# Renaming of the weight-magnitude path (semaphores, row view, helper, tensor names) and the reordering of one step table

A Trainium2 kernel in raw Bass, reviewed for correctness before it was run.

## The reference

~~~python
import numpy as np
import jax
import jax.numpy as jnp
def _softmax(x, axis=-1):
    return jax.nn.softmax(x, axis=axis)
def _gelu(x):
    return jax.nn.gelu(x, approximate=True)
def _silu(x):
    return jax.nn.silu(x)
def _sigmoid(x):
    return jax.nn.sigmoid(x)
def _layernorm(x, axis=-1, eps=1e-05):
    m = jnp.mean(x, axis=axis, keepdims=True)
    v = jnp.var(x, axis=axis, keepdims=True)
    return (x - m) / jnp.sqrt(v + eps)
def _scatter_add(tgt, idx, src, axis=0):
    return tgt.at[idx].add(src)
def _segment_sum(src, seg, n):
    return jax.ops.segment_sum(src, seg, n)
kernel_name = 'mk_sandwich_d1_jaxref_r4_057d17'
def setup_inputs(seed: int=0):
    np.random.seed(seed)
    _w = jnp.asarray
    def _L0_attn_setup():
        import jax, jax.numpy as jnp
        import numpy as np
        K_FACTOR = 0.5
        key = jax.random.key(seed)
        k1, k2, k3, k4 = jax.random.split(key, 4)
        B, S, H, I = (1, 512, 1024, 2752)
        x = jax.random.normal(k1, (B, S, H), dtype=jnp.float32)
        w_gate = jax.random.normal(k2, (I, H), dtype=jnp.float32) * 0.02
        w_up = jax.random.normal(k3, (I, H), dtype=jnp.float32) * 0.02
        w_down = jax.random.normal(k4, (H, I), dtype=jnp.float32) * 0.02
        return {'x': x, 'w_gate': w_gate, 'w_up': w_up, 'w_down': w_down}
    _L0_attn_in = _L0_attn_setup()
    def _L0_ffn_setup():
        import jax, jax.numpy as jnp
        import numpy as np
        GROUP = 64
        def dequantize(W_q, scale, zero):
            out, half = W_q.shape
            hi = W_q >> 4 & 15
            lo = W_q & 15
            w = jnp.stack([hi, lo], axis=-1).reshape(out, half * 2).astype(scale.dtype)
            w = w.reshape(out, -1, GROUP)
            w = (w - zero[:, :, None]) * scale[:, :, None]
            return w.reshape(out, half * 2)
        key = jax.random.key(seed)
        ks = jax.random.split(key, 10)
        hidden, inter = (1024, 2752)
        B, S = (4, 256)
        x = jax.random.normal(ks[0], (B, S, hidden), dtype=jnp.float32)
        gate_Wq = jax.random.randint(ks[1], (inter, hidden // 2), 0, 64, dtype=jnp.int32)
        up_Wq = jax.random.randint(ks[2], (inter, hidden // 2), 0, 64, dtype=jnp.int32)
        down_Wq = jax.random.randint(ks[3], (hidden, inter // 2), 0, 64, dtype=jnp.int32)
        gate_scale = jax.random.uniform(ks[4], (inter, hidden // GROUP)) * 0.01 + 0.0001
        gate_zero = jax.random.uniform(ks[5], (inter, hidden // GROUP)) * 15.0
        up_scale = jax.random.uniform(ks[6], (inter, hidden // GROUP)) * 0.01 + 0.0001
        up_zero = jax.random.uniform(ks[7], (inter, hidden // GROUP)) * 15.0
        down_scale = jax.random.uniform(ks[8], (hidden, inter // GROUP)) * 0.01 + 0.0001
        down_zero = jax.random.uniform(ks[9], (hidden, inter // GROUP)) * 15.0
        return {'x': x, 'gate_Wq': gate_Wq, 'up_Wq': up_Wq, 'down_Wq': down_Wq, 'gate_scale': gate_scale, 'gate_zero': gate_zero, 'up_scale': up_scale, 'up_zero': up_zero, 'down_scale': down_scale, 'down_zero': down_zero}
    _L0_ffn_in = _L0_ffn_setup()
    _d = {'L0_attn_x': _L0_attn_in['x'], 'L0_attn_w_gate': _L0_attn_in['w_gate'], 'L0_attn_w_up': _L0_attn_in['w_up'], 'L0_attn_w_down': _L0_attn_in['w_down'], 'L0_ffn_gate_Wq': _L0_ffn_in['gate_Wq'], 'L0_ffn_up_Wq': _L0_ffn_in['up_Wq'], 'L0_ffn_down_Wq': _L0_ffn_in['down_Wq'], 'L0_ffn_gate_scale': _L0_ffn_in['gate_scale'], 'L0_ffn_gate_zero': _L0_ffn_in['gate_zero'], 'L0_ffn_up_scale': _L0_ffn_in['up_scale'], 'L0_ffn_up_zero': _L0_ffn_in['up_zero'], 'L0_ffn_down_scale': _L0_ffn_in['down_scale'], 'L0_ffn_down_zero': _L0_ffn_in['down_zero']}
    _x0 = _d['L0_attn_x']
    _d['L0_attn_x'] = jax.random.normal(jax.random.fold_in(jax.random.key(seed), 1), (1, 2048, 1024), dtype=_x0.dtype)
    del _x0
    return _d
def reference(L0_attn_x, L0_attn_w_gate, L0_attn_w_up, L0_attn_w_down, L0_ffn_gate_Wq, L0_ffn_up_Wq, L0_ffn_down_Wq, L0_ffn_gate_scale, L0_ffn_gate_zero, L0_ffn_up_scale, L0_ffn_up_zero, L0_ffn_down_scale, L0_ffn_down_zero):
    def _L0_attn_ref(x, w_gate, w_up, w_down):
        import jax, jax.numpy as jnp
        import numpy as np
        K_FACTOR = 0.5
        s = jax.nn.silu(jnp.einsum('bsh,ih->bsi', x, w_gate))
        B, S, I = s.shape
        k = int(K_FACTOR * I)
        _, idx = jax.lax.top_k(-jnp.abs(s), k)
        flat = s.reshape(B * S, I)
        rows = jnp.arange(B * S)[:, None]
        flat = flat.at[rows, idx.reshape(B * S, k)].set(0.0)
        s = flat.reshape(B, S, I)
        s = s * jnp.einsum('bsh,ih->bsi', x, w_up)
        return jnp.einsum('bsi,hi->bsh', s, w_down)
    def _L0_ffn_ref(x, gate_Wq, up_Wq, down_Wq, gate_scale, gate_zero, up_scale, up_zero, down_scale, down_zero):
        import jax, jax.numpy as jnp
        import numpy as np
        GROUP = 64
        def dequantize(W_q, scale, zero):
            out, half = W_q.shape
            hi = W_q >> 4 & 15
            lo = W_q & 15
            w = jnp.stack([hi, lo], axis=-1).reshape(out, half * 2).astype(scale.dtype)
            w = w.reshape(out, -1, GROUP)
            w = (w - zero[:, :, None]) * scale[:, :, None]
            return w.reshape(out, half * 2)
        Wg = dequantize(gate_Wq, gate_scale, gate_zero)
        Wu = dequantize(up_Wq, up_scale, up_zero)
        Wd = dequantize(down_Wq, down_scale, down_zero)
        g = jnp.einsum('bsh,ih->bsi', x, Wg)
        u = jnp.einsum('bsh,ih->bsi', x, Wu)
        h = jax.nn.silu(g) * u
        return jnp.einsum('bsi,hi->bsh', h, Wd)
    x = L0_attn_x
    x = x + _layernorm(_L0_attn_ref(_layernorm(x, axis=-1), L0_attn_w_gate, L0_attn_w_up, L0_attn_w_down), axis=-1)
    x = x + _layernorm(_L0_ffn_ref(_layernorm(x, axis=-1), L0_ffn_gate_Wq, L0_ffn_up_Wq, L0_ffn_down_Wq, L0_ffn_gate_scale, L0_ffn_gate_zero, L0_ffn_up_scale, L0_ffn_up_zero, L0_ffn_down_scale, L0_ffn_down_zero), axis=-1)
    return x
_drawn_inputs = setup_inputs
def setup_inputs(seed=0):
    import zlib
    import numpy as np
    out = dict(_drawn_inputs(seed))
    spreads = {}
    factors = {}
    for name, (base, spread) in spreads.items():
        noise = np.random.default_rng([zlib.crc32(name.encode()), seed]).standard_normal(out[name].shape)
        drawn = base * np.exp(spread * noise) if base else spread * noise
        out[name] = jnp.asarray(drawn.astype(out[name].dtype))
    for name, factor in factors.items():
        out[name] = (out[name] * factor).astype(out[name].dtype)
    return out
~~~

## The kernel before

This version passed the check below.

Parts that the change does not touch are left out, as marked.

~~~python
from contextlib import ExitStack
import concourse.bass as bass
from concourse import mybir
FP32 = mybir.dt.float32
FP16 = mybir.dt.float16
INT32 = mybir.dt.int32
INT16 = mybir.dt.int16
BF16 = mybir.dt.bfloat16
U8 = mybir.dt.uint8
ALU = mybir.AluOpType
ACT = mybir.ActivationFunctionType
AX = mybir.AxisListType
RMAX = bass.bass_isa.ReduceOp.max
P = 128
TOKENS, D, I, GROUP = 2048, 1024, 2752, 64
NT = TOKENS // P
KB = D // P
NCH = 8
CW = I // NCH
JB = (I // 2 + P - 1) // P
IB = 2 * JB
PL = I // 2 - (JB - 1) * P
NU, UW = 8, D // 8
GU, DU = 2 * KB * CW, 2 * IB * UW
BT = 4
NB = NT // BT
DROPPED = I // 2
EPS = 1e-5
TOP = 2.0 ** 14
H_TOP = 2.0 ** 15
XS = 2.0 ** 10
TINY = 2.0 ** -100
EXP_BITS, ABS_BITS = 0x7F800000, 0x7FFFFFFF
NBITS = 31
AG, BG, BU, BD, AU, AD = range(6)
TPARTS = (8, 8, IB - 16)
UP_STEPS = (2, 3, 3, 3)
SUMS_AT = ((0, 3), (1, 0), (2, 1), (2, 3))
TOP_STEPS = NBITS - 16
SLOTS = 3 * sum(UP_STEPS)
DOWN_A_STEPS = ((0, 0, 1, 2), (2, 2, 2, 2), (2, 2, 2, 2), (0, 0, 0, 0))
GATE_STEPS = ((0, 0, 0, 1), (1, 1, 1, 1), (1, 1, 1, 1), (1, 1, 1, 0)) + ((0,) * 4,) * 4
UP_B_STEPS = ((1,) * 4,) * 7 + ((0,) * 4,)
DOWN_B_STEPS_AT = ((0, 3), (1, 0), (1, 1))
class Steps:
    def __init__(self, sem):
        self.sem, self.base, self.n = sem, 0, 0
    def add(self, instruction, by=1):
        instruction.then_inc(self.sem, by)
        self.n += by
        return self.base + self.n
    def enter(self, i, per):
        kept = (self.base, self.n, per)
        self.base, self.n = i * per + (self.base + self.n), 0
        return kept
    def leave(self, kept, rounds):
        base, n, per = kept
        assert self.n == per, (self.n, per)
        self.base, self.n = base, n + rounds * per
def build(nc, x_in, wg_a, wu_a, wd_a, qg, qu, qd, sg, zg, su, zu, sd, zd, out):
    ctx = ExitStack()
    with ctx:
        def sb(name, shape, dt):
            return ctx.enter_context(nc.sbuf_tensor(name, shape, dt))
        def sem(name):
            return ctx.enter_context(nc.semaphore(name))
        def sems(name, n):
            return [sem(f"{name}{j}") for j in range(n)]
        def dram(name, shape, dt):
            return nc.dram_tensor(name, shape, dt, kind="Internal").ap()
        s_dram = dram("s_dram", (NT, P, I), FP32)
        m_dram = dram("m_dram", (NT, P, I), FP32)
        u_dram = dram("u_dram", (NT, P, I), FP32)
        x1_dram = dram("x1_dram", (NT, P, D), FP32)
        first_dram = dram("first_dram", (6 + BT, P, 1), FP32)
        wd_dram = [dram(f"wd{n}_dram", (NU, P, DU), FP16) for n in range(2)]
        wgu_dram = [dram(f"wgu{n}_dram", (NCH, P, GU), FP16) for n in range(2)]
        TR = sb("transposed", [P, NT * 2 * KB * P], FP16)
        W = sb("weights", [P, 2, 2 * DU], FP16)
        S = sb("rows", [P, BT, IB * P], FP32)
        A = sb("search_rows", [P, 3 * I + 64], FP32)
        JUNK = sb("junk", [P, 2, IB * P], U8)
        Y = sb("y_rows", [P, BT, D], FP32)
        ident = sb("ident", [P, P], FP32)
        bitf = sb("bit_values", [P, SLOTS], FP32)
        bitn = sb("next_bits", [P, SLOTS], INT32)
        mx = sb("maxima", [P, 24 + 6], FP32)
        gmx = sb("global_maxima", [P, 6], FP32)
        mul = sb("scales", [P, 6], FP32)
        un = sb("unscales", [P, 6], FP32)
        st = sb("stats", [P, BT, 12], FP32)
        mv = sb("mean_var", [P, BT, 2], FP32)
        rs = sb("rstd", [P, BT], FP32)
        rx = sb("rstd_scaled", [P, BT], FP32)
        half = sb("minus_half", [P, BT], FP32)
        cand = sb("candidates", [P, 2], INT32)
        flip = sb("flips", [P, 2], INT32)
        cnt = sb("counts", [P, 2], FP32)
        fin = sb("ranks_dropped", [P, 4], FP32)
        hsum = sb("h_sums", [P, BT, NCH + 1], FP32)
        hs = sb("h_scales", [P, 2, BT], FP32)
        inv = sb("h_unscales", [P, 2, BT], FP32)
        PS = ctx.enter_context(nc.psum_tensor("psum", [P, 8, 512], FP32))
        xT_a = TR[:, :].rearrange("p (t h k m) -> p t h k m", t=NT, h=2, k=KB)
        HB, XB = BT * 2 * IB * P, BT * 2 * KB * P
        hT = TR[:, 0:HB].rearrange("p (t h k m) -> p t h k m", t=BT, h=2, k=IB)
        junk_b = TR[:, 0:NCH * BT * CW].rearrange("p (c t n) -> p c t n", c=NCH, t=BT)
        xT_b = TR[:, HB:HB + XB].rearrange("p (t h k m) -> p t h k m", t=BT, h=2, k=KB)
        x1_row = TR[:, HB + XB:HB + XB + 2 * D].bitcast(FP32)
        a_row = [A[:, k * I:(k + 1) * I] for k in range(3)]
        upper = a_row[2][:, 0:I // 2].bitcast(BF16)
        upper_junk = a_row[2][:, I // 2:I].bitcast(BF16)
        m_row = A[:, 2 * I:2 * I + IB * UW]
        x_half = [A[:, n * BT * D:(n + 1) * BT * D].rearrange("p (t n) -> p t n", t=BT) for n in range(2)]
        x_place = [x_half[0], x_half[1], Y[:, :, :], x_half[0]]
        wa = W[:, :, :].rearrange("p s n -> p (s n)")[:, 0:4 * GU].rearrange("p (c h n) -> p c h n", c=4, h=2)
        w_down = [W[:, s, :].rearrange("p (u h k n) -> p u h k n", u=2, h=2, k=IB) for s in range(2)]
        w_f32 = W[:, :, :].rearrange("p s n -> p (s n)").bitcast(FP32)
        ZW = JB * UW
        bounds_in = [(w_f32[:, (2 * n) * ZW:(2 * n + 1) * ZW], w_f32[:, (2 * n + 1) * ZW:(2 * n + 2) * ZW])
                     for n in range(3)]
        def w_gu(slot, part):
            return W[:, slot, part * GU:(part + 1) * GU].rearrange("p (h k n) -> p h k n", h=2, k=KB)
        def tp(slot, n):
            return PS[:, 2 * slot:2 * slot + 2, :].rearrange("p b n -> p (b n)")[:, 0:n * P]
        def raw(slot, n):
            return S[:, slot, 0:n]
        def flat(ap):
            return ap.rearrange("p k m -> p (k m)")
        stage = [Y[:, 2 * g:2 * g + 2, :].rearrange("p a n -> p (a n)")[:, 0:BT * CW]
                 .rearrange("p (u n) -> p u n", u=BT) for g in range(2)]
        BOUNDS = ((zg, sg, P, CW), (zu, su, P, CW), (zd, sd, 4 * NU, ZW))
        UNITS = ((qg, zg, sg, KB, CW, BG), (qu, zu, su, KB, CW, BU), (qd, zd, sd, 32, ZW, BD))
        ident_ready = sem("ident_ready")
        zs_full, x_full = sem("zs_full"), sems("x_full", 4)
        max_full = sems("max_full", 4)
        max_next = sem("max_next")
        max_read = sem("max_read")
        maxima_ready, global_ready = sem("maxima_ready"), sem("global_ready")
        scales_ready = sem("scales_ready")
        var_ready, rstd_ready = sem("var_ready"), sem("rstd_ready")
        xs_ready = sem("xs_ready")
        tp_done = sems("tp_done", 2)
        hi_done = sems("hi_done", 2)
        lo_done = sems("lo_done", 2)
        chunk_full = sem("chunk_full")
        split_hi, split_lo = sem("split_hi"), sem("split_lo")
        unit_full, unit_zs = sem("unit_full"), sem("unit_zs")
        w_ready = sem("w_ready")
        u_hi, u_lo = sem("unit_hi"), sem("unit_lo")
        u_stored = sem("unit_stored")
        mm_done = sems("mm_done", BT)
        bank_free = sems("bank_free", BT)
        stored = sems("stored", 2)
        s_full = sems("s_full", 2)
        cand_ready = sems("cand_ready", 2)
        act_count = sem("act_count")
        kill_ready, s_again = sem("kill_ready"), sem("s_again")
        m_ready, m_stored = sem("masked_ready"), sems("masked_stored", 2)
        m_full = sem("masked_full")
        us_ready = sem("us_ready")
        su_ready, sum_ready = sem("su_ready"), sem("sum_ready")
        h_ready = sem("h_ready")
        row_full = sems("row_full", BT)
        x1_full = sem("x1_full")
        w_full = sems("w_full", 2)
        x1_ready, x1_stored = sem("x1_ready"), sem("x1_stored")
        hb_ready = sem("hb_ready")
        out_ready, out_stored = sem("out_ready"), sems("out_stored", BT)
        dve_steps, pool_steps = sem("dve_steps"), sem("pool_steps")
        passed = {e.engine: sem(f"passed{n}") for n, e in
# ... lines 172 to 175 left out
        G_BLOCKS, G_PER = 2 * NCH * NB, 4 + NCH + NCH + 4
        G_GATE, G_UP, G_DOWN = 4, 4 + NCH, 4 + 2 * NCH
        T_BLOCKS, T_PER = (NT + 6) // 2, (3 * BT + BT + 3 * BT) // 2
        T_X, T_H = 6, 6 + BT
        T_A = (T_H + 3 * BT, T_H + 3 * BT + 3, 0, 3)
# ... lines 181 to 187 left out
            with engine.Fori(0, 3) as i:
                body(i, True)
            body(3, False)
        def for_blocks(engine, body):
            with engine.Fori(0, NB - 1) as b:
                body(b, True)
            body(NB - 1, False)
        @block.sync
        def _(sp):
            def x_batch(n):
                if n == 3:
                    for s in range(2):
                        sp.wait_ge(tp_done[s], 2)
                sp.dma_start(x_place[n], x_in[BT * n:BT * (n + 1)].rearrange("t p n -> p t n"))\
                    .then_inc(x_full[n], 16)
            def chunk_in(j):
                if j >= 4:
                    sp.wait_ge(max_read, j - 3)
                sp.dma_start(raw(j % 4, KB * CW), wg_a[(j + 4) % 8]).then_inc(max_full[j % 4], 16)
            x_batch(0)
            x_batch(1)
            chunk_in(0)
            chunk_in(1)
            x_batch(2)
            chunk_in(2)
            for n, (z, s, rows, cols) in enumerate(BOUNDS):
                for dst, src in zip(bounds_in[n], (z, s)):
                    sp.dma_start(dst[0:rows, 0:cols], src.rearrange("c g n -> (c g) n")).then_inc(zs_full, 16)
            chunk_in(3)
            x_batch(3)
            for j in range(4, 8):
                chunk_in(j)
            for s in range(2):
                sp.wait_ge(tp_done[s], NT // 2)
            sp.wait_ge(split_lo, 4)
            def chunk(i, ph):
                src, off = (wg_a, 4) if ph == 0 else (wu_a, 4 * (ph - 1))
                sp.wait_ge(split_lo, i + 4 * (ph + 1))
                alone(sp)
                sp.dma_start(raw(0, KB * CW), src[i + off]).then_inc(chunk_full, 16)
            def unit(n, src, c, width, zeros_scales=None):
                sp.wait_ge(w_ready if zeros_scales else u_lo, n + 1)
                alone(sp)
                dst = raw(1, width).bitcast(INT32) if zeros_scales else raw(1, width)
                sp.dma_start(dst, src[c]).then_inc(unit_full, 16)
                if zeros_scales:
                    z, s, rep, cols = zeros_scales
                    for k, a in ((0, z), (1, s)):
                        sp.dma_start(a_row[k][:, 0:cols], a[c].unsqueeze(1).to_broadcast([P // rep, rep, cols]))\
                            .then_inc(unit_zs, 16)
            def for_maximum(i, ph, k):
                src, n = (wu_a, KB * CW) if ph == 0 else (wd_a, IB * UW)
                sp.wait_ge(max_read, i * 2 + (8 * (ph + 1) + k))
                alone(sp)
                sp.dma_start(m_row[:, 0:n], src[i * 2 + k]).then_inc(max_next, 16)
            for ph in range(2):
                with sp.Fori(0, 4) as i:
                    chunk(i, ph)
                    for k, (q, z, s, rep, cols, _) in enumerate(UNITS):
                        unit(i * 3 + (12 * ph + k), q, i + 4 * ph, q.shape[-1], (z, s, rep, cols))
                        if k != 2:
                            for_maximum(i, ph, k)
            def search_rows(first, first_stored=None):
                for k in range(2):
                    if first_stored is not None:
                        sp.wait_ge(m_stored[k], first_stored)
                        alone(sp)
                    sp.dma_start(a_row[k], s_dram[first + k]).then_inc(s_full[k], 16)
            def again(first, k):
                sp.wait_ge(kill_ready, first + (k + 1))
                alone(sp)
                sp.dma_start(a_row[2], s_dram[first + k]).then_inc(s_again, 16)
            def mask_rows(first):
                for k in range(2):
                    again(first, k)
            for s in range(2):
                sp.wait_ge(stored[s], 16 * (NCH * NB // 2 + 1))
            sp.wait_ge(u_lo, 25)
            sp.wait_ge(max_read, 24)
            sp.wait_ge(split_lo, 12)
            search_rows(0)
            with sp.Fori(0, 4) as i:
                chunk(i, 2)
                unit(i + 24, wd_a, i, IB * UW)
            mask_rows(0)
            search_rows(2, 16 * 2)
            with sp.Fori(0, 4) as i:
                unit(i + 28, wd_a, i + 4, IB * UW)
            again(2, 0)
            def masked_row(b, k):
                sp.wait_ge(m_stored[k], b * 16 + 48)
                alone(sp)
                if k:
                    sp.wait_ge(su_ready, b * BT + (BT + 1))
                else:
                    sp.wait_ge(m_ready, b * BT + (BT + (3 if isinstance(b, int) else 2)))
                alone(sp)
                sp.dma_start(a_row[2], m_dram[b * BT + (BT + k)]).then_inc(m_full, 16)
            def load_weights(b, *ns):
                for n in ns:
# ... lines 288 to 290 left out
                    alone(sp)
                    src = wd_dram[n % 16 // 12] if n % 16 < 4 or n % 16 >= 12 else wgu_dram[(n - 4) // 4]
                    size = src.shape[-1]
                    sp.dma_start(W[:, n % 2, 0:2 * size].rearrange("p (u n) -> p u n", u=2),
                                 src[2 * (n % 4):2 * (n % 4) + 2].rearrange("u p n -> p u n"))\
                        .then_inc(w_full[n % 2], 16)
            masked_row(-1, 0)
# ... lines 298 to 309 left out
            def blocks(b, search):
                def weights(*ns):
                    load_weights(b, *ns)
                first = b * BT + BT
                weights(1)
                if search:
                    sp.wait_ge(su_ready, first)
                    alone(sp)
                    search_rows(first)
                for t in range(BT):
                    g = T_A[t] + 2
# ... lines 321 to 324 left out
                if search:
                    mask_rows(first)
                weights(8)
                if search:
                    search_rows(first + 2, b * 16 + 48)
                weights(9, 10, 11, 12, 13)
                if search:
# ... lines 332 to 334 left out
                    for t in range(BT):
                        g = T_H + 3 * t + 2
                        sp.wait_ge(tp_done[g % 2], use(b, g) + 1)
                        alone(sp)
                        sp.dma_start(S[:, t, 0:I], u_dram[first + t]).then_inc(row_full[t], 16)
                        if t == 1:
                            masked_row(b, 1)
                    sp.wait_ge(su_ready, first + 2)
                    alone(sp)
                    sp.dma_start(a_row[2], s_dram[first + 2]).then_inc(s_again, 16)
                weights(14)
                if search:
                    sp.wait_ge(us_ready, b * 2 + 1)
                    alone(sp)
                    sp.dma_start(a_row[2], s_dram[first + 3]).then_inc(s_again, 16)
                weights(15)
                if search:
# ... lines 352 to 356 left out
                    alone(sp)
                    sp.dma_start(x1_row, x1_dram[b * BT + t]).then_inc(x1_full, 16)
            for_blocks(sp, blocks)
        @block.gpsimd
        def _(pool):
            nc.gpsimd.memset(ident[:, :], 0.0).then_inc(pool_steps, 1)
            nc.gpsimd.memset(half[:, :], -0.5).then_inc(pool_steps, 1)
            pool.wait_ge(pool_steps, 2)
            nc.gpsimd.affine_select(out=ident[:, :], in_=ident[:, :], compare_op=ALU.not_equal, fill=1.0, base=0,
                                    pattern=[[-1, P]], channel_multiplier=1).then_inc(ident_ready, 1)
            pool.wait_ge(ident_ready, 1)
            for n, done in enumerate((u_stored, *stored, *m_stored, x1_stored, *out_stored)):
                pool.dma_start(first_dram[n], ident[:, 0:1]).then_inc(done, 16)
            def rstd(n, cols):
                pool.wait_ge(var_ready, n + 1)
                nc.gpsimd.tensor_tensor(rs[:, cols], mv[:, cols, 1], half[:, cols], ALU.pow).then_inc(rstd_ready, 1)
            def over_partitions(n, cols):
                pool.wait_ge(maxima_ready, n)
                nc.gpsimd.partition_all_reduce(gmx[:, cols], mx[:, 24 + cols.start:24 + cols.stop], P, RMAX)\
                    .then_inc(global_ready, 1)
            for n in range(4):
                rstd(n, slice(0, BT))
            over_partitions(1, slice(0, 4))
            def stage_out(ph, i, tq):
                dst, c = s_dram if ph < 2 else u_dram, i + 4 * (ph % 2)
                pool.wait_ge(bank_free[BT - 1], i * 4 + (16 * ph + tq + 2))
                alone(pool)
                pool.dma_start(dst[BT * tq:BT * (tq + 1)].rearrange("t p (c n) -> p t c n", c=NCH)[:, :, c, :],
                               stage[tq % 2]).then_inc(stored[tq % 2], 16)
            def unit_out(n, dst):
                pool.wait_ge(u_lo, n + 2)
                alone(pool)
                pool.dma_start(dst, raw(2, dst.shape[-1] // 2).bitcast(FP16)).then_inc(u_stored, 16)
            def masked_out(tile, k):
                pool.wait_ge(m_ready, tile + 1)
                alone(pool)
                pool.dma_start(m_dram[tile], a_row[k]).then_inc(m_stored[k], 16)
            for ph in range(2):
                with pool.Fori(0, 4) as i:
                    for tq in range(4):
                        stage_out(ph, i, tq)
# ... lines 398 to 400 left out
            for ph in range(2, 4):
                def up_round(i, search):
                    for tq in range(4):
# ... lines 404 to 406 left out
                        if not search and tq >= 2 and ph == 2:
                            masked_out(2 * (ph - 2) + (tq - 2), tq - 2)
                rounds(pool, up_round)
            def blocks(b, search):
                n = b * (3 * BT) + 4
                for t in range(BT):
                    rstd(n + 2 * t, slice(t, t + 1))
                    pool.wait_ge(x1_ready, b * BT + (t + 1))
                    alone(pool)
                    pool.dma_start(x1_dram[b * BT + t], Y[:, t, :]).then_inc(x1_stored, 16)
                    rstd(n + (2 * t + 1), slice(t, t + 1))
                if search:
                    for k in range(2):
                        masked_out(b * BT + (BT + k), k)
                for t in range(BT):
                    rstd(n + (2 * BT + t), slice(t, t + 1))
                    pool.wait_ge(out_ready, b * BT + (t + 2))
                    alone(pool)
                    pool.dma_start(out[b * BT + t], Y[:, t, :]).then_inc(out_stored[t], 16)
            for_blocks(pool, blocks)
            for t in range(BT):
                pool.wait_ge(out_stored[t], 16 * (NB + 1))
        @block.scalar
        def _(act):
            for u in range(BT):
                act.sem_inc(bank_free[u], 1)
            def high(slot, n_use, dst, n):
                act.wait_ge(tp_done[slot], n_use + 1)
                nc.scalar.activation(dst, tp(slot, n), ACT.Copy).then_inc(hi_done[slot], 1)
            def x_high(n):
                for t in range(BT * n, BT * (n + 1)):
                    high(t % 2, t // 2, flat(xT_a[:, t, 0, :, :]), KB)
            def split_high(place, src, m):
                nc.scalar.activation(wa[:, place, 0, :], src, ACT.Copy, scale=mul[:, m:m + 1]).then_inc(split_hi, 1)
            def magnitudes(at, src):
                nc.scalar.activation(JUNK[:, 1, 0:src.shape[-1]], src, ACT.Abs, accum_out=mx[:, at])\
                    .then_inc(max_read, 1)
            for j in range(8):
                if j:
                    act.wait_ge(max_read, j)
                act.wait_ge(max_full[j % 4], 16 * (j // 4 + 1))
                magnitudes(slice(j, j + 1), raw(j % 4, KB * CW))
                if j in (1, 3, 5):
                    x_high((1, 3, 5).index(j))
            act.wait_ge(scales_ready, 1)
            for j in range(4):
                act.wait_ge(max_full[j], 32)
                split_high(j, raw(j, KB * CW), AG)
                if j == 0:
                    x_high(3)
            def count(b, pair, j, summed=None):
                if summed is not None:
                    act.wait_ge(sum_ready, summed)
                act.wait_ge(cand_ready[0], pair_base(b, pair, NBITS + 1, SLOTS + 1) + j + 1)
                nc.scalar.activation(JUNK[:, 1, 0:I], a_row[0], ACT.Sign, scale=-1.0,
                                     bias=cand[:, 0:1].bitcast(FP32), accum_out=cnt[:, 0:1]).then_inc(act_count, 1)
            def evacuate(ph, i, tq, u):
                m = AG if ph < 2 else AU
                if u == 0:
                    act.wait_ge(stored[tq % 2], i * 32 + (16 * (8 * ph + tq // 2 + 1)))
                act.wait_ge(mm_done[u], i * 4 + (16 * ph + tq + 1))
                nc.scalar.activation(stage[tq % 2][:, u, :], PS[:, 4 + u, 0:CW], ACT.Silu if ph < 2 else ACT.Copy,
                                     scale=un[:, m:m + 1]).then_inc(bank_free[u], 1)
            def unit_high(n, width, src, mi):
                act.wait_ge(u_stored, n * 16 + 16)
                nc.scalar.activation(raw(2, width).bitcast(FP16)[:, 0:width], src, ACT.Copy,
                                     scale=mul[:, mi:mi + 1]).then_inc(u_hi, 1)
            def next_chunk(ph, i):
                act.wait_ge(chunk_full, i * 16 + (64 * ph + 16))
                alone(act)
                split_high(i, raw(0, KB * CW), AG if ph == 0 else AU)
            for ph in range(2):
                with act.Fori(0, 4) as i:
                    for tq in range(4):
                        for u in range(BT):
                            evacuate(ph, i, tq, u)
                        if tq < 3:
                            n, mi = i * 3 + (12 * ph + tq), UNITS[tq][-1]
                            width = KB * CW if mi != BD else IB * UW
                            act.wait_ge(w_ready, n + 2)
                            unit_high(n, width, raw(3, width), mi)
                        if tq < 2:
                            act.wait_ge(max_next, i * 32 + (128 * ph + 16 * (tq + 1)))
                            act.wait_ge(max_read, i * 2 + (8 * (ph + 1) + tq))
                            alone(act)
                            magnitudes(bass.ds(i * 2 + (8 * (ph + 1) + tq), 1),
                                       m_row[:, 0:KB * CW if ph == 0 else IB * UW])
                    if ph == 1:
                        act.wait_ge(scales_ready, 2)
                    next_chunk(ph, i)
            def sum_of(b, t):
                if not isinstance(b, int) and t < 2:
                    act.wait_ge(act_count, pair_base(b, 1, NBITS, SLOTS) + (NBITS - 2 + t))
                elif t:
                    act.wait_ge(sum_ready, (b + 1) * (BT * NCH + BT) + t)
                act.wait_ge(su_ready, b * BT + (BT + t + 1))
                nc.scalar.activation(JUNK[:, 1, 0:I], S[:, t, 0:I], ACT.Abs, accum_out=hsum[:, t, 0:1])\
                    .then_inc(sum_ready, 1)
            def h_high(b, g0, t):
                for part, n in enumerate(TPARTS):
                    g = g0 + part
                    high(g % 2, use(b, g), flat(hT[:, t, 0, 8 * part:8 * part + n, :]), n)
            act.wait_ge(scales_ready, 3)
            for ph in range(2, 4):
                def up_round(i, search):
                    for tq in range(4):
# ... lines 513 to 519 left out
                        if tq == 1:
                            n = i + (24 + 4 * (ph - 2))
                            act.wait_ge(unit_full, n * 16 + 16)
                            unit_high(n, IB * UW, raw(1, IB * UW), AD)
                    if ph == 2:
                        next_chunk(ph, i)
# ... lines 526 to 532 left out
            def blocks(b, search):
                def x_high_b(t):
                    high(t % 2, use(b, T_X + t), flat(xT_b[:, t, 0, :, :]), KB)
                def y_rows(g0, layer, c, t):
                    if layer == 0 and c == 0:
                        act.wait_ge(out_stored[t], b * 16 + 16)
                    act.wait_ge(mm_done[t], group(b, g0 + c) + 1)
                    nc.scalar.activation(Y[:, t, 2 * UW * c:2 * UW * (c + 1)], PS[:, 4 + t, 0:2 * UW], ACT.Copy,
                                         scale=inv[:, layer, t:t + 1]).then_inc(bank_free[t], 1)
                def silu(c, t):
# ... lines 543 to 577 left out
                for c in range(4):
                    for t in range(BT):
# ... lines 580 to 582 left out
                        if search and (c, t) in DOWN_B_STEPS_AT:
                            n = DOWN_B_STEPS_AT.index((c, t))
                            count(b, 1, j, (b + 1) * (BT * NCH + BT) + n if n else None)
                            j += 1
                        if search and (c, t) in SUMS_AT:
                            sum_of(b, SUMS_AT.index((c, t)))
                        if search and c == 3 and 1 <= t <= 2:
                            h_high(b, T_A[t - 1], t - 1)
            for_blocks(act, blocks)
        @block.vector
        def _(dve):
            step = Steps(dve_steps)
            def then(ins, apart=False):
                dve.wait_ge(dve_steps, step.add(ins))
                if apart:
                    alone(dve)
            dve.sem_inc(u_lo, 1)
            dve.sem_inc(w_ready, 1)
            dve.sem_inc(lo_done[0], 1)
            dve.sem_inc(lo_done[1], 1)
            dve.sem_inc(out_ready, 1)
            for j in range(SLOTS):
                nc.vector.memset(bitf[:, j:j + 1], float(2 ** (NBITS - 1 - j)) if j < NBITS else 0.0)
                nc.vector.memset(bitn[:, j:j + 1], 2 ** (NBITS - 2 - j) if j < NBITS - 1 else 0)
            nc.vector.memset(hsum[:, :, :], TINY)
            then(nc.vector.memset(mx[:, 24:30], 0.0))
            def scales(n, first, matrix, cols, x_cols):
                dve.wait_ge(max_read, first + 8)
                nc.vector.tensor_reduce(out=mx[:, 24 + matrix:25 + matrix], in_=mx[:, first:first + 8], op=ALU.max,
                                        axis=AX.X).then_inc(maxima_ready, 1)
                dve.wait_ge(global_ready, n)
                g = gmx[:, cols]
                then(nc.vector.tensor_scalar(g, g, TINY, None, ALU.max))
                then(nc.vector.tensor_scalar(g.bitcast(INT32), g.bitcast(INT32), EXP_BITS, None, ALU.bitwise_and))
                then(nc.vector.reciprocal(mul[:, cols], g))
                then(nc.vector.tensor_scalar(un[:, cols], g, 1.0 / TOP, None, ALU.mult))
                if x_cols:
                    then(nc.vector.tensor_scalar(un[:, x_cols], un[:, x_cols], 1.0 / XS, None, ALU.mult))
                nc.vector.tensor_scalar(mul[:, cols], mul[:, cols], TOP, None, ALU.mult).then_inc(scales_ready, 1)
                dve.wait_ge(scales_ready, n)
            def statistics(rows, t):
                h = D // 2
                nc.vector.bn_stats(st[:, t, 0:6], rows[:, 0:h])
                return nc.vector.bn_stats(st[:, t, 6:12], rows[:, h:D])
            def low(slot, n_use, dst, hi, n):
                dve.wait_ge(hi_done[slot], n_use + 1)
                nc.vector.tensor_tensor(dst, tp(slot, n), hi, ALU.subtract).then_inc(lo_done[slot], 1)
# ... lines 630 to 644 left out
            def x_low(n):
                for t in range(BT * n, BT * (n + 1)):
                    low(t % 2, t // 2, flat(xT_a[:, t, 1, :, :]), flat(xT_a[:, t, 0, :, :]), KB)
            def split_low(n, place, src, m):
                dve.wait_ge(split_hi, n + 1)
                nc.vector.scalar_tensor_tensor(out=wa[:, place, 1, :], in0=src, scalar=mul[:, m:m + 1],
                                               in1=wa[:, place, 0, :], op0=ALU.mult, op1=ALU.subtract)\
                    .then_inc(split_lo, 1)
# ... lines 653 to 658 left out
            for n, (_, _, rows, cols) in enumerate(BOUNDS):
# ... lines 660 to 662 left out
                at = 24 + (BG, BU, BD)[n]
                then(nc.vector.tensor_reduce(out=mx[0:rows, at:at + 1], in_=z, op=ALU.max, axis=AX.X,
                                             apply_absolute_value=True))
            x_low(2)
            normalised(3)
            scales(1, 0, AG, slice(0, 4), slice(0, 3))
            split_low(0, 0, raw(0, KB * CW), AG)
            x_low(3)
            for j in range(1, 4):
                split_low(j, j, raw(j, KB * CW), AG)
            dve.wait_ge(split_lo, 4)
            def dequantise(n, k, width, blocks):
                q = raw(1, blocks * width).bitcast(INT32).rearrange("p (j n) -> p j n", j=blocks)
                w = raw(3, 2 * blocks * width)
                w4 = w.rearrange("p (j e n) -> p j e n", j=blocks, e=2)
                wi = w.bitcast(INT32).rearrange("p (j e n) -> p j e n", j=blocks, e=2)
# ... lines 679 to 691 left out
            def unit_low(n, w, mi):
                width = w.shape[-1]
                hl = raw(2, width).bitcast(FP16)
                dve.wait_ge(u_hi, n + 1)
                nc.vector.scalar_tensor_tensor(out=hl[:, width:2 * width], in0=w, scalar=mul[:, mi:mi + 1],
                                               in1=hl[:, 0:width], op0=ALU.mult, op1=ALU.subtract).then_inc(u_lo, 1)
            for ph in range(2):
                with dve.Fori(0, 4) as i:
                    kept = step.enter(i, 6)
                    for k, (_, _, _, _, _, mi) in enumerate(UNITS):
                        n = i * 3 + (12 * ph + k)
                        dve.wait_ge(u_lo, n + 1)
                        w = dequantise(n, k, CW if k < 2 else UW, KB // 2 if k < 2 else JB)
                        unit_low(n, w, mi)
                    split_low(i + 4 * (ph + 1), i, raw(0, KB * CW), AG if ph == 0 else AU)
                    step.leave(kept, 4)
                scales(2 + ph, 8 * (ph + 1), AU + ph, slice(4 + ph, 5 + ph), slice(4, 5) if ph == 0 else None)
# ... lines 709 to 743 left out
            def threshold(b, pair, k):
                T = cand[:, k:k + 1]
# ... lines 746 to 773 left out
            def mask(b, pair, k):
                first = 2 * pair if b is None else b * BT + (BT + 2 * pair)
                if k:
                    dve.wait_ge(m_ready, first + k)
                threshold(b, pair, k)
                ties(k, first + (k + 1))
                masked(k, None if b is not None and pair else first + (k + 1))
            def scales_of(tiles, sums):
                a = hs[:, 0, tiles]
                then(nc.vector.tensor_reduce(out=a, in_=sums, op=ALU.add, axis=AX.X))
                then(nc.vector.reciprocal(a, a))
                then(nc.vector.tensor_scalar(a.bitcast(INT32), a.bitcast(INT32), EXP_BITS, None, ALU.bitwise_and))
# ... lines 786 to 815 left out
            for ph in range(2, 4):
                start_pair(None, ph - 2, 16 * (ph - 1))
                def up_round(i, search):
                    n = i + (24 + 4 * (ph - 2))
                    if search:
                        kept = step.enter(i, 3 * sum(UP_STEPS))
                        for k in range(sum(UP_STEPS)):
                            search_step(None, ph - 2, i * sum(UP_STEPS) + k)
                            if k == sum(UP_STEPS[:2]) - 1:
                                unit_low(n, raw(1, IB * UW), AD)
                    else:
                        mask(None, ph - 2, 0)
                        unit_low(n, raw(1, IB * UW), AD)
                        if ph == 2:
                            mask(None, 0, 1)
                            split_low(15, 3, raw(0, KB * CW), AU)
                            return
                        for t in range(2):
# ... lines 834 to 842 left out
                    if ph == 2:
                        split_low(i + 12, i, raw(0, KB * CW), AU)
                    if search:
                        step.leave(kept, 3)
# ... lines 847 to 956 left out
        def _(pe):
# ... lines 958 to 991 left out
            def h_transposed(b, g0, ready, n_ready, t):
# ... lines 993 to 995 left out
                for part, n in enumerate(TPARTS):
                    g = g0 + part
                    def block_rows(k):
                        kb = 8 * part + k
                        return rows[:, kb // 2, kb % 2, 0:PL if kb >= IB - 2 else P]
                    transposes(g % 2, use(b, g), block_rows, n)
            for t in range(2):
                h_transposed(-1, T_A[t], h_ready, t + 1, t)
            def blocks(b, search):
                def split(b, g):
                    pe.wait_ge(lo_done[g % 2], use(b, g) + 2)
                def down(g0, n0, c, t):
# ... lines 1008 to 1012 left out
                    products(t, lambda h, kb, m: hT[0:m, t, h, kb, :],
                             lambda h, kb, m: w_down[n % 2][0:m, :, h, kb, :], IB, 2 * UW, PL)
                def gate_up(g0, n0, c, t):
                    n = n0 + c // 2
# ... lines 1017 to 1058 left out
_NAMES = ["x", "wg_a", "wu_a", "wd_a", "qg", "qu", "qd", "sg", "zg", "su", "zu", "sd", "zd"]
def kernel(L0_attn_x, L0_attn_w_gate, L0_attn_w_up, L0_attn_w_down, L0_ffn_gate_Wq, L0_ffn_up_Wq, L0_ffn_down_Wq,
# ... lines 1061 to 1073 left out
    def down_units(w):
        w = padded(w, IB * P).reshape(JB, P, 2, NU, UW)
        return w.transpose(3, 1, 0, 2, 4).reshape(NU, P, IB * UW)
    def packed_units(w):
        w = padded(w, JB * P).reshape(JB, P, NU, UW)
        return w.transpose(2, 1, 0, 3).reshape(NU, P, JB * UW)
    def group_units(a):
        a = padded(a, JB * 4).reshape(JB, 4, NU, UW)
        return a.transpose(2, 1, 0, 3).reshape(NU, 4, JB * UW)
    arrays = {
        "x": np.asarray(L0_attn_x).reshape(NT, P, D),
        "wg_a": contraction_chunks(L0_attn_w_gate).reshape(NCH, P, KB * CW),
        "wu_a": contraction_chunks(L0_attn_w_up).reshape(NCH, P, KB * CW),
        "wd_a": down_units(L0_attn_w_down),
# ... lines 1088 to 1096 left out
    args = [nc.dram_tensor(f"in_{n}", arrays[n].shape, mybir.dt.from_np(arrays[n].dtype), kind="ExternalInput").ap()
            for n in _NAMES]
    out = nc.dram_tensor("out", (NT, P, D), FP32, kind="ExternalOutput").ap()
# ... lines 1100 to 1103 left out
~~~

## The change

The scales of the three attention weight matrices come from row sums of absolute values, which bound the largest entry and are not maxima. The change makes the names say so: `max_*` semaphores become `mag_*`, `maxima_ready` becomes `bounds_ready`, `m_row` becomes `mag_row`, `for_maximum` becomes `for_magnitudes`, and the tensors behind `mx` and `gmx` are called bounds. `SUMS_AT` moves next to `DOWN_B_STEPS_AT`, which is used in the same loop. Instructions, their order and the memory layout are meant to stay as they were.

~~~diff
--- before.py
+++ after.py
@@ -34,15 +34,15 @@
 NBITS = 31
 AG, BG, BU, BD, AU, AD = range(6)
 TPARTS = (8, 8, IB - 16)
 UP_STEPS = (2, 3, 3, 3)
-SUMS_AT = ((0, 3), (1, 0), (2, 1), (2, 3))
 TOP_STEPS = NBITS - 16
 SLOTS = 3 * sum(UP_STEPS)
 DOWN_A_STEPS = ((0, 0, 1, 2), (2, 2, 2, 2), (2, 2, 2, 2), (0, 0, 0, 0))
 GATE_STEPS = ((0, 0, 0, 1), (1, 1, 1, 1), (1, 1, 1, 1), (1, 1, 1, 0)) + ((0,) * 4,) * 4
 UP_B_STEPS = ((1,) * 4,) * 7 + ((0,) * 4,)
 DOWN_B_STEPS_AT = ((0, 3), (1, 0), (1, 1))
+SUMS_AT = ((0, 3), (1, 0), (2, 1), (2, 3))
 class Steps:
     def __init__(self, sem):
         self.sem, self.base, self.n = sem, 0, 0
     def add(self, instruction, by=1):
@@ -83,10 +83,10 @@
         Y = sb("y_rows", [P, BT, D], FP32)
         ident = sb("ident", [P, P], FP32)
         bitf = sb("bit_values", [P, SLOTS], FP32)
         bitn = sb("next_bits", [P, SLOTS], INT32)
-        mx = sb("maxima", [P, 24 + 6], FP32)
-        gmx = sb("global_maxima", [P, 6], FP32)
+        mx = sb("bounds", [P, 24 + 6], FP32)
+        gmx = sb("global_bounds", [P, 6], FP32)
         mul = sb("scales", [P, 6], FP32)
         un = sb("unscales", [P, 6], FP32)
         st = sb("stats", [P, BT, 12], FP32)
         mv = sb("mean_var", [P, BT, 2], FP32)
@@ -109,9 +109,9 @@
         x1_row = TR[:, HB + XB:HB + XB + 2 * D].bitcast(FP32)
         a_row = [A[:, k * I:(k + 1) * I] for k in range(3)]
         upper = a_row[2][:, 0:I // 2].bitcast(BF16)
         upper_junk = a_row[2][:, I // 2:I].bitcast(BF16)
-        m_row = A[:, 2 * I:2 * I + IB * UW]
+        mag_row = A[:, 2 * I:2 * I + IB * UW]
         x_half = [A[:, n * BT * D:(n + 1) * BT * D].rearrange("p (t n) -> p t n", t=BT) for n in range(2)]
         x_place = [x_half[0], x_half[1], Y[:, :, :], x_half[0]]
         wa = W[:, :, :].rearrange("p s n -> p (s n)")[:, 0:4 * GU].rearrange("p (c h n) -> p c h n", c=4, h=2)
         w_down = [W[:, s, :].rearrange("p (u h k n) -> p u h k n", u=2, h=2, k=IB) for s in range(2)]
@@ -132,12 +132,12 @@
         BOUNDS = ((zg, sg, P, CW), (zu, su, P, CW), (zd, sd, 4 * NU, ZW))
         UNITS = ((qg, zg, sg, KB, CW, BG), (qu, zu, su, KB, CW, BU), (qd, zd, sd, 32, ZW, BD))
         ident_ready = sem("ident_ready")
         zs_full, x_full = sem("zs_full"), sems("x_full", 4)
-        max_full = sems("max_full", 4)
-        max_next = sem("max_next")
-        max_read = sem("max_read")
-        maxima_ready, global_ready = sem("maxima_ready"), sem("global_ready")
+        mag_full = sems("mag_full", 4)
+        mag_next = sem("mag_next")
+        mag_read = sem("mag_read")
+        bounds_ready, global_ready = sem("bounds_ready"), sem("global_ready")
         scales_ready = sem("scales_ready")
         var_ready, rstd_ready = sem("var_ready"), sem("rstd_ready")
         xs_ready = sem("xs_ready")
         tp_done = sems("tp_done", 2)
@@ -201,10 +201,10 @@
                 sp.dma_start(x_place[n], x_in[BT * n:BT * (n + 1)].rearrange("t p n -> p t n"))\
                     .then_inc(x_full[n], 16)
             def chunk_in(j):
                 if j >= 4:
-                    sp.wait_ge(max_read, j - 3)
-                sp.dma_start(raw(j % 4, KB * CW), wg_a[(j + 4) % 8]).then_inc(max_full[j % 4], 16)
+                    sp.wait_ge(mag_read, j - 3)
+                sp.dma_start(raw(j % 4, KB * CW), wg_a[(j + 4) % 8]).then_inc(mag_full[j % 4], 16)
             x_batch(0)
             x_batch(1)
             chunk_in(0)
             chunk_in(1)
@@ -234,20 +234,20 @@
                     z, s, rep, cols = zeros_scales
                     for k, a in ((0, z), (1, s)):
                         sp.dma_start(a_row[k][:, 0:cols], a[c].unsqueeze(1).to_broadcast([P // rep, rep, cols]))\
                             .then_inc(unit_zs, 16)
-            def for_maximum(i, ph, k):
+            def for_magnitudes(i, ph, k):
                 src, n = (wu_a, KB * CW) if ph == 0 else (wd_a, IB * UW)
-                sp.wait_ge(max_read, i * 2 + (8 * (ph + 1) + k))
+                sp.wait_ge(mag_read, i * 2 + (8 * (ph + 1) + k))
                 alone(sp)
-                sp.dma_start(m_row[:, 0:n], src[i * 2 + k]).then_inc(max_next, 16)
+                sp.dma_start(mag_row[:, 0:n], src[i * 2 + k]).then_inc(mag_next, 16)
             for ph in range(2):
                 with sp.Fori(0, 4) as i:
                     chunk(i, ph)
                     for k, (q, z, s, rep, cols, _) in enumerate(UNITS):
                         unit(i * 3 + (12 * ph + k), q, i + 4 * ph, q.shape[-1], (z, s, rep, cols))
                         if k != 2:
-                            for_maximum(i, ph, k)
+                            for_magnitudes(i, ph, k)
             def search_rows(first, first_stored=None):
                 for k in range(2):
                     if first_stored is not None:
                         sp.wait_ge(m_stored[k], first_stored)
@@ -262,9 +262,9 @@
                     again(first, k)
             for s in range(2):
                 sp.wait_ge(stored[s], 16 * (NCH * NB // 2 + 1))
             sp.wait_ge(u_lo, 25)
-            sp.wait_ge(max_read, 24)
+            sp.wait_ge(mag_read, 24)
             sp.wait_ge(split_lo, 12)
             search_rows(0)
             with sp.Fori(0, 4) as i:
                 chunk(i, 2)
@@ -370,9 +370,9 @@
             def rstd(n, cols):
                 pool.wait_ge(var_ready, n + 1)
                 nc.gpsimd.tensor_tensor(rs[:, cols], mv[:, cols, 1], half[:, cols], ALU.pow).then_inc(rstd_ready, 1)
             def over_partitions(n, cols):
-                pool.wait_ge(maxima_ready, n)
+                pool.wait_ge(bounds_ready, n)
                 nc.gpsimd.partition_all_reduce(gmx[:, cols], mx[:, 24 + cols.start:24 + cols.stop], P, RMAX)\
                     .then_inc(global_ready, 1)
             for n in range(4):
                 rstd(n, slice(0, BT))
@@ -439,19 +439,19 @@
             def split_high(place, src, m):
                 nc.scalar.activation(wa[:, place, 0, :], src, ACT.Copy, scale=mul[:, m:m + 1]).then_inc(split_hi, 1)
             def magnitudes(at, src):
                 nc.scalar.activation(JUNK[:, 1, 0:src.shape[-1]], src, ACT.Abs, accum_out=mx[:, at])\
-                    .then_inc(max_read, 1)
+                    .then_inc(mag_read, 1)
             for j in range(8):
                 if j:
-                    act.wait_ge(max_read, j)
-                act.wait_ge(max_full[j % 4], 16 * (j // 4 + 1))
+                    act.wait_ge(mag_read, j)
+                act.wait_ge(mag_full[j % 4], 16 * (j // 4 + 1))
                 magnitudes(slice(j, j + 1), raw(j % 4, KB * CW))
                 if j in (1, 3, 5):
                     x_high((1, 3, 5).index(j))
             act.wait_ge(scales_ready, 1)
             for j in range(4):
-                act.wait_ge(max_full[j], 32)
+                act.wait_ge(mag_full[j], 32)
                 split_high(j, raw(j, KB * CW), AG)
                 if j == 0:
                     x_high(3)
             def count(b, pair, j, summed=None):
@@ -485,13 +485,13 @@
                             width = KB * CW if mi != BD else IB * UW
                             act.wait_ge(w_ready, n + 2)
                             unit_high(n, width, raw(3, width), mi)
                         if tq < 2:
-                            act.wait_ge(max_next, i * 32 + (128 * ph + 16 * (tq + 1)))
-                            act.wait_ge(max_read, i * 2 + (8 * (ph + 1) + tq))
+                            act.wait_ge(mag_next, i * 32 + (128 * ph + 16 * (tq + 1)))
+                            act.wait_ge(mag_read, i * 2 + (8 * (ph + 1) + tq))
                             alone(act)
                             magnitudes(bass.ds(i * 2 + (8 * (ph + 1) + tq), 1),
-                                       m_row[:, 0:KB * CW if ph == 0 else IB * UW])
+                                       mag_row[:, 0:KB * CW if ph == 0 else IB * UW])
                     if ph == 1:
                         act.wait_ge(scales_ready, 2)
                     next_chunk(ph, i)
             def sum_of(b, t):
@@ -606,11 +606,11 @@
                 nc.vector.memset(bitn[:, j:j + 1], 2 ** (NBITS - 2 - j) if j < NBITS - 1 else 0)
             nc.vector.memset(hsum[:, :, :], TINY)
             then(nc.vector.memset(mx[:, 24:30], 0.0))
             def scales(n, first, matrix, cols, x_cols):
-                dve.wait_ge(max_read, first + 8)
+                dve.wait_ge(mag_read, first + 8)
                 nc.vector.tensor_reduce(out=mx[:, 24 + matrix:25 + matrix], in_=mx[:, first:first + 8], op=ALU.max,
-                                        axis=AX.X).then_inc(maxima_ready, 1)
+                                        axis=AX.X).then_inc(bounds_ready, 1)
                 dve.wait_ge(global_ready, n)
                 g = gmx[:, cols]
                 then(nc.vector.tensor_scalar(g, g, TINY, None, ALU.max))
                 then(nc.vector.tensor_scalar(g.bitcast(INT32), g.bitcast(INT32), EXP_BITS, None, ALU.bitwise_and))
~~~

## The check

The check is the build for the chip, then a run in the instruction-level simulator with its race detector on. The run must end, and the outputs must be finite and agree with the reference within bounds. The ways it can end:

A. it passes
B. a data race: two accesses to the same memory (SBUF, PSUM or DRAM) that nothing orders, a PSUM bank conflict among them
C. a semaphore race: a wait that different increments can meet, or an increment or clear that is not ordered with a wait and can change what the wait sees
D. deadlock or hang: instructions wait on each other for ever, whether the build finds the cycle, the simulator stops, or the run times out
E. NaN or inf turns up in an output or on the way
F. wrong values: finite, but they differ from the reference by more than the check allows
G. a read of memory that was never written or still holds another tile's data, or an access out of bounds
H. the build refuses the kernel: no space, an operand or instruction that the hardware rules do not allow, or a check of the builder such as low-precision accumulation
I. the chip stops the program with an error

## The review, before the run

The diff touches identifiers, two tensor name strings, several semaphore name strings and the place of one module constant. The risks are a missed or crossed rename, a name collision, and a changed allocation order. Each renamed object is traced below.

**`mag_full` (four semaphores).** `chunk_in` increments `mag_full[j % 4]` for j = 0..7, so each reaches 32. The scalar engine waits `16 * (j // 4 + 1)`, then 32 before `split_high`. The second load of a slot waits `mag_read, j - 3`, which means chunk j-4 has been read. The index and counts are unchanged. Safe.

**`mag_read`.** `magnitudes` increments it once per call: 8 in the prologue, then 2 per trip over 4 trips and 2 phases, for 24 in all.
- `scales` waits `first + 8`, which is 8, 16 and 24.
- The sync engine waits 24 before `search_rows(0)`.
- `for_magnitudes` waits `i * 2 + (8 * (ph + 1) + k)`, at most 6 + 16 + 1 = 23. This is the count after the previous use of `mag_row`.
- The scalar engine waits for the same value before its own read.

Every producer and consumer shown is renamed together. Safe.

**`mag_next`.** There are 16 loads of 16, so the total is 256. The last wait is 96 + 128 + 32 = 256. Per trip, two loads meet the `i * 32` step, and four trips meet the `128 * ph` step. Safe.

**`bounds_ready` and `global_ready`.** `scales` increments `bounds_ready` once per call. `over_partitions(n, ...)` waits for n, and the vector engine then waits `global_ready, n`. Both ends of `bounds_ready` use the new name. Safe.

**`mag_row`.** It is still `A[:, 2 * I:2 * I + IB * UW]`. With 2816 columns from 2I, it ends at 3I + 64, exactly the end of `A`. The load and the `magnitudes` read use the same widths, `KB * CW` = 2752 and `IB * UW` = 2816. Safe.

**`mx` columns.** The magnitudes fill columns 0..23; the dynamic index tops out at 6 + 16 + 1 = 23. Columns 24..29 hold the per-matrix bounds and are cleared by the memset. Only the tensor's name string changes; its shape, dtype and place in the allocation sequence stay the same. Safe.

**Name collisions.** No other SBUF tensor shown is called `bounds` or `global_bounds`. The Python constant `BOUNDS` and the list `bounds_in` are different identifiers. `mag_full0..3`, `mag_next`, `mag_read` and `bounds_ready` clash with no semaphore shown; `masked_full` is distinct. The nested function `magnitudes` belongs to the scalar block and `for_magnitudes` to the sync block, so neither shadows the other.

**`SUMS_AT`.** The tuple has the same value and is still defined at module level before `build`. Nothing between the old and new positions reads it. Its uses, `(c, t) in SUMS_AT` and `SUMS_AT.index((c, t))`, run when the kernel is built. Safe.

**Allocation and ordering.** Semaphores are created in the same sequence and number. No wait, increment, DMA or Fori bound changes, so the race detector sees the same program as before.

**Numerics.** The sum of |w| was already what `accum_out` produced, and it bounds the maximum. With g its power-of-two floor, |w| < 2g and the scaled value stays under 2^15, inside fp16. No arithmetic changes.

**Least trusted place.** An old identifier could survive in lines that are left out, such as the pool lines between the phases or the vector search helpers. That would raise a NameError when the kernel is built. Those lines are stated to be untouched. The visible protocol also closes without them: all 24 reads, all 16 in-loop loads and all eight initial loads are accounted for. The search and masking code shown addresses the shared row as `a_row[2]`, `upper` or `upper_junk`, not by the renamed view.

Chances: A 96%, B 0.5%, C 0.5%, D 0.5%, E 0.3%, F 0.6%, G 0.3%, H 1.2%, I 0.1%.

Forecast: A

## The result

The version passed the check.

## Why

The version before passed the same check, and the diff changes only identifiers, name strings and the place of one constant. What remains to explain is why every rename stayed consistent and why the protocol behind the names still closes.

**`mag_read`.** Only `magnitudes` increments it, by 1. There are 8 calls in the prologue and 2 per trip over 4 trips and 2 phases, so the total is 24. The waits `first + 8` are 8, 16 and 24, and the last sync wait is `sp.wait_ge(mag_read, 24)`. Both sides carry the new name.

**`mag_next` and `mag_row`.** All loads share one semaphore. The Trainium skill's page on DMA bandwidth and descriptors warns that two transfers in flight on one semaphore can together fill a count before the first has landed.

Here only one load at a time is in flight on `mag_next`. `sp.wait_ge(mag_read, i * 2 + (8 * (ph + 1) + k))` holds each load until the previous contents have been read. That read itself waited for its own load through `act.wait_ge(mag_next, i * 32 + (128 * ph + 16 * (tq + 1)))`. Sixteen loads of 16 give 256, and the largest wait is 96 + 128 + 32 = 256.

**`mag_full`.** Up to four prologue loads may be in flight, and each slot has its own semaphore. A slot's second load waits `mag_read, j - 3`, so each semaphore steps cleanly from 16 to 32.

**`bounds_ready`.** `scales` increments it once per call. `pool.wait_ge(bounds_ready, n)` takes the n-th count, and the vector engine then waits `global_ready, n`.

**Extent of `mag_row`.** 2I + IB·UW = 5504 + 2816 = 8320, which is 3I + 64, the width of `A`.

**`SUMS_AT`.** It has the same value and is still a module constant ahead of `build`, whose code uses it only when the kernel is built.

Small slips that would have broken it (none was run):
- A wait left on an old name would raise a NameError during the build, since the old semaphore variable no longer exists.
- Swapping two new names is worse, because both exist. If `for_magnitudes` waited on `mag_next`, its first wait would be for 8 while the count was 0. Only that same sync stream increments `mag_next`, so the run would hang.
- If `split_high`'s wait for 32 were on `mag_read`, it would never be met, because that count ends at 24.
- If `mag_row` were a word wider, it would leave `A`.

The pass settles that no name left over in the elided lines matters and that no tensor or semaphore name collides in a way that the check catches. It does not show that the two versions emit identical instructions, because no comparison of the two instruction streams is shown.

## On a chip

The pass does not show how the chip's activation functions compare with the simulator's. The Trainium skill's page on ScalarE activation tables says the engine evaluates piecewise cubics with per-function error budgets, and nothing shown says whether the simulator reproduces them. Nothing seen in the change itself adds a chip risk, since by the diff no instruction, wait count or view offset was altered.

## The review in hindsight

The forecast was right. The deciding step was to take each renamed object in turn, find both its producers and its consumers, and total the counts: 24 for `mag_read`, and 256 for `mag_next` against a largest wait of 256. Together with the unchanged value of `SUMS_AT` and the exact end of `mag_row` at 3I + 64, that closed the visible code.

It put its remaining doubt in an old name surviving in elided lines, and said that this would fail while the kernel was built. That was the correct failure mode for a stale name.

Two points could have been spelled out. The review counted `mag_next` correctly but did not say why one semaphore is enough for all sixteen loads; the answer is that the `mag_read` wait leaves a single load in flight.

It also did not mention that `mag_row` overlaps `x_half[1]`, which covers columns 4096 to 8191 of `A`. The sync engine's `sp.wait_ge(tp_done[s], NT // 2)` stands before the loops that load `mag_row`. Neither omission changed the verdict, because the diff changes neither ordering.

## What to carry to other kernels

For a rename across engines, list every increment and every wait of each renamed semaphore and recount the totals. A stale name that nothing else binds stops the build when its line runs, but two live names exchanged can hang or race. Where one semaphore serves a series of DMA loads that are waited for one at a time, not together by their total, find the wait that keeps a single load in flight, because by the Trainium skill's DMA page partial completions of two transfers can add up to a full count. For a moved module constant, check that its value is the same and that nothing between the old and new places reads it.
